# A change to a kernel

A Trainium2 kernel in Tile for eight cores. Each change is traced through the code before it is run; then its result is given, and at the end why.

## The inputs

The reference program's inputs, by name, type and shape, before any split over the cores:

~~~text
L0_attn_in_features: bfloat16 [2, 2048, 256]
L0_attn_q_proj_weight: bfloat16 [256, 256]
L0_attn_k_proj_weight: bfloat16 [256, 256]
L0_attn_v_proj_weight: bfloat16 [256, 256]
L0_attn_o_proj_weight: bfloat16 [256, 256]
L0_ffn_router_DE: bfloat16 [256, 8]
L0_ffn_w_in_shared_FD: bfloat16 [512, 256]
L0_ffn_w_out_shared_DF: bfloat16 [256, 512]
L0_ffn_w_swiglu_FD: bfloat16 [512, 256]
L0_ffn_w_in_eDF: bfloat16 [8, 256, 512]
L0_ffn_w_swiglu_eDF: bfloat16 [8, 256, 512]
L0_ffn_w_out_eFD: bfloat16 [8, 512, 256]
L1_attn_W: bfloat16 [512, 256]
L1_ffn_W1: bfloat16 [1024, 256]
L1_ffn_b1: bfloat16 [1024]
L1_ffn_W2: bfloat16 [256, 1024]
L1_ffn_b2: bfloat16 [256]
~~~

## The kernel

This version passes the check below.

~~~python
import concourse.bass as bass
import concourse.tile as tile
from concourse import mybir
from concourse.masks import make_identity
BF = mybir.dt.bfloat16
F32 = mybir.dt.float32
F16 = mybir.dt.float16
AF = mybir.ActivationFunctionType
OP = mybir.AluOpType
AX = mybir.AxisListType
GROUPS = [list(range(8))]
NEG = -30000.0
EPS = 1e-5
NB = 4
def input_shard_spec():
    return {
        "L0_attn_q_proj_weight": (("core_b", "hbm"), None),
        "L0_attn_k_proj_weight": (("core_b", "hbm"), None),
        "L0_attn_v_proj_weight": (("core_b", "hbm"), None),
    }
class K:
    def __init__(self, tc, ins, outs):
        self.tc, self.nc, self.ins, self.out = tc, tc.nc, ins, outs[0]
    def wt(self, shape, dtype=F32):
        return self.pw.tile(shape, dtype, name="w", tag="w")
    def setup(self):
        nc, tc, ins = self.nc, self.tc, self.ins
        cp = self.cp
        xf = ins["L0_attn_in_features"][:, :, :].rearrange("b s d -> (b s) d")
        self.xf = xf
        pid = nc.sync.partition_id()
        self.pid = pid
        self.xall = [self.sp.tile([128, 4, 256], BF, name=f"xall{i}", tag="n2", bufs=5) for i in range(4)]
        wq = cp.tile([64, 256], BF, name="wq")
        wk = cp.tile([64, 256], BF, name="wk")
        wv = cp.tile([64, 256], BF, name="wv")
        nc.scalar.dma_start(out=wq[:], in_=ins["L0_attn_q_proj_weight"][:, :])
        nc.scalar.dma_start(out=wk[:], in_=ins["L0_attn_k_proj_weight"][:, :])
        nc.scalar.dma_start(out=wv[:], in_=ins["L0_attn_v_proj_weight"][:, :])
        base = (pid // 4) * 2048
        for i in range(4):
            nc.sync.dma_start(
                out=self.xall[i][:],
                in_=xf[bass.ds(base + 512 * i, 512), :].rearrange("(n p) d -> p n d", p=128))
        self.own = base + (pid % 4) * 128
        self.g_pe = (nc.tensor.partition_id() // 4) * 4
        self.g_dve = (nc.vector.partition_id() // 4) * 4
        self.ident = cp.tile([128, 128], BF, name="ident")
        make_identity(nc, self.ident[:])
        self.identf = cp.tile([128, 128], F32, name="identf")
        nc.vector.tensor_copy(self.identf[:], self.ident[:])
        self.ones = cp.tile([128, 128], BF, name="ones")
        nc.vector.memset(self.ones[:], 1.0)
        self.onesf = cp.tile([128, 128], F32, name="onesf")
        nc.vector.memset(self.onesf[:], 1.0)
        self.mhalf = cp.tile([128, 4], F32, name="mhalf")
        nc.vector.memset(self.mhalf[:], -0.5)
        self.selT = cp.tile([128, 4], F32, name="selT")
        nc.vector.tensor_copy(self.selT[:], self.ident[:].rearrange("p (h j) -> p h j", j=32)[:, :, 16])
        self.wqT = cp.tile([128, 2, 128], BF, name="wqT")
        self.wkT = cp.tile([128, 2, 128], BF, name="wkT")
        self.wvT = cp.tile([128, 2, 64], BF, name="wvT")
        nc.vector.memset(self.wqT[:], 0.0)
        nc.vector.memset(self.wkT[:], 0.0)
        for w, dst, sc in ((wq, self.wqT, 0.25), (wk, self.wkT, 1.0), (wv, self.wvT, 1.0)):
            ps = self.wt([128, 2, 64], BF)
            for k in range(2):
                nc.tensor.transpose(ps[:, k, :], w[:, 128 * k:128 * k + 128], self.ident[:64, :64])
            if dst is self.wvT:
                nc.scalar.activation(dst[:], ps[:], AF.Copy)
            else:
                nc.scalar.activation(
                    dst[:].rearrange("p k (h j) -> p k h j", j=32)[:, :, :, 0:16],
                    ps[:].rearrange("p k (h j) -> p k h j", j=16), AF.Copy, scale=sc)
        self.qT = [cp.tile([128, 512], BF, name=f"qT{i}") for i in range(4)]
        self.kT = [cp.tile([128, 512], BF, name=f"kT{i}") for i in range(4)]
        self.On = [cp.tile([128, 8, 128], BF, name=f"On{i}") for i in range(2)]
        for t in self.On:
            nc.gpsimd.memset(t[:], 0.0)
        self.va = [cp.tile([128, 4, 4, 32], BF, name=f"va{i}") for i in range(4)]
        for i in range(4):
            nc.gpsimd.memset(self.va[i][:], 0.0)
            nc.gpsimd.memset(self.va[i][:, :, :, 16:17], 1.0)
    def load_weights(self):
        nc, cp, ins = self.nc, self.cp, self.ins
        wo = cp.tile([128, 2, 256], BF, name="wo")
        nc.sync.dma_start(out=wo[:], in_=ins["L0_attn_o_proj_weight"][:, :].rearrange("(k p) v -> p k v", p=128))
        router = cp.tile([128, 2, 8], BF, name="router")
        nc.sync.dma_start(out=router[:], in_=ins["L0_ffn_router_DE"][:, :].rearrange("(k p) e -> p k e", p=128))
        self.router = router
        self.win, self.wsw, self.wout = [], [], []
        for e in range(8):
            a = cp.tile([128, 2, 512], BF, name=f"win{e}")
            b = cp.tile([128, 2, 512], BF, name=f"wsw{e}")
            c = cp.tile([128, 4, 256], BF, name=f"wout{e}")
            nc.sync.dma_start(out=a[:], in_=ins["L0_ffn_w_in_eDF"][e, :, :].rearrange("(k p) f -> p k f", p=128))
            nc.sync.dma_start(out=b[:], in_=ins["L0_ffn_w_swiglu_eDF"][e, :, :].rearrange("(k p) f -> p k f", p=128))
            nc.sync.dma_start(out=c[:], in_=ins["L0_ffn_w_out_eFD"][e, :, :].rearrange("(k p) d -> p k d", p=128))
            self.win.append(a)
            self.wsw.append(b)
            self.wout.append(c)
        wsi = self.sp.tile([128, 4, 256], BF, name="wsi", tag="n2", bufs=5)
        wss = self.sp.tile([128, 4, 256], BF, name="wss", tag="n2", bufs=5)
        wso = self.sp.tile([128, 2, 512], BF, name="wso", tag="n2", bufs=5)
        nc.sync.dma_start(out=wsi[:], in_=ins["L0_ffn_w_in_shared_FD"][:, :].rearrange("(k p) d -> p k d", p=128))
        nc.sync.dma_start(out=wss[:], in_=ins["L0_ffn_w_swiglu_FD"][:, :].rearrange("(k p) d -> p k d", p=128))
        nc.sync.dma_start(out=wso[:], in_=ins["L0_ffn_w_out_shared_DF"][:, :].rearrange("(k p) f -> p k f", p=128))
        self.wk1 = cp.tile([128, 2, 256], BF, name="wk1")
        wv1 = self.sp.tile([128, 2, 256], BF, name="wv1", tag="n2", bufs=5)
        W = ins["L1_attn_W"]
        nc.sync.dma_start(out=self.wk1[:], in_=W[0:256, :].rearrange("(k p) d -> p k d", p=128))
        nc.sync.dma_start(out=wv1[:], in_=W[256:512, :].rearrange("(k p) d -> p k d", p=128))
        w1 = self.sp.tile([128, 8, 256], BF, name="w1", tag="n4", bufs=2)
        w2 = self.sp.tile([128, 2, 1024], BF, name="w2", tag="n4", bufs=2)
        self.b1 = cp.tile([8, 128], BF, name="b1")
        self.b2 = cp.tile([1, 256], BF, name="b2")
        nc.sync.dma_start(out=w1[:], in_=ins["L1_ffn_W1"][:, :].rearrange("(k p) d -> p k d", p=128))
        nc.sync.dma_start(out=w2[:], in_=ins["L1_ffn_W2"][:, :].rearrange("(k p) f -> p k f", p=128))
        nc.sync.dma_start(out=self.b1[:], in_=ins["L1_ffn_b1"][:].rearrange("(o f) -> o f", o=8))
        nc.sync.dma_start(out=self.b2[:], in_=ins["L1_ffn_b2"][:].rearrange("(o f) -> o f", o=1))
        yield 14000.0
        wop = self.sp.tile([128, 2, 16, 32], BF, name="wop", tag="hT", bufs=1)
        nc.gpsimd.memset(wop[:], 0.0)
        for k in range(2):
            nc.gpsimd.tensor_copy(wop[:, k, :, 0:16], wo[:, k, :].rearrange("p (h j) -> p h j", j=16))
        self.woT = cp.tile([128, 4, 256], BF, name="woT")
        yield self.v("pool", 2000)
        ps = self.wt([128, 4, 256], BF)
        for g in range(4):
            for k in range(2):
                nc.tensor.transpose(ps[:, g, 128 * k:128 * k + 128],
                                    wop[:, k, 4 * g:4 * g + 4, :].rearrange("p h j -> p (h j)"), self.ident[:])
        nc.vector.tensor_copy(self.woT[:], ps[:])
        self.events["wo"] = self.v("dve", 662, self.pe(8 * 60))
        yield 30000.0
        def transposed(src, nk, cols, name, thr=None):
            dst = cp.tile([128, cols // 128, nk * 128], BF, name=name)
            n = cols // 128
            per = min(n, max(1, 1024 // (nk * 128)))
            for c0 in range(0, n, per):
                ps = self.wt([128, per, nk * 128], BF)
                for c in range(c0, c0 + per):
                    for k in range(nk):
                        nc.tensor.transpose(ps[:, c - c0, 128 * k:128 * k + 128],
                                            src[:, k, 128 * c:128 * c + 128], self.ident[:])
                d = dst[:, c0:c0 + per, :]
                if thr is None:
                    nc.vector.tensor_copy(d, ps[:])
                    r = self.v("dve", 662, self.pe(8 * 60))
                else:
                    b = self.sp.tile([128, per, nk * 128], BF, name="qb", tag="qb", bufs=1)
                    nc.vector.tensor_scalar(out=b[:], in0=ps[:], scalar1=thr[:, 1:2], scalar2=None, op0=OP.is_lt)
                    nc.vector.scalar_tensor_tensor(out=d, in0=ps[:], scalar=thr[:, 0:1], in1=b[:],
                                                   op0=OP.is_gt, op1=OP.subtract)
                    r = self.v("dve", 2000, self.pe(8 * 60))
                self.wr = r
                yield r
            return dst
        self.wsiT = yield from transposed(wsi, 4, 256, "wsiT")
        self.wssT = yield from transposed(wss, 4, 256, "wssT")
        self.wsoT = yield from transposed(wso, 2, 512, "wsoT")
        self.events["shared"] = self.wr
        self.wv1T = yield from transposed(wv1, 2, 256, "wv1T")
        self.events["l1w"] = self.wr
        for nm, w in (("1", w1), ("2", w2)):
            wf = w[:].rearrange("p a b -> p (a b)")
            sa = cp.tile([128, 4], F32, name="as" + nm)
            for q in range(4):
                nc.vector.tensor_reduce(out=sa[:, q:q + 1], in_=wf[:, 512 * q:512 * q + 512], axis=AX.X, op=OP.add,
                                        apply_absolute_value=True)
                yield self.v("dve", 600)
            ps = self.wt([128, 4])
            nc.tensor.matmul(ps[:], lhsT=self.onesf[:], rhs=sa[:], start=True, stop=True)
            thr = cp.tile([128, 2], F32, name="thr" + nm)
            tot = cp.tile([128, 1], F32, name="tot" + nm)
            nc.vector.tensor_reduce(out=tot[:], in_=ps[:], axis=AX.X, op=OP.add)
            nc.vector.tensor_scalar(out=thr[:, 0:1], in0=tot[:], scalar1=0.5 / 262144.0, scalar2=0.5 * EPS,
                                    op0=OP.mult, op1=OP.add)
            nc.vector.tensor_scalar(out=thr[:, 1:2], in0=thr[:, 0:1], scalar1=-1.0, scalar2=None, op0=OP.mult)
            yield self.v("dve", 210, self.pe(60))
            if nm == "1":
                self.w1T = yield from transposed(w, 8, 256, "w1T", thr)
            else:
                self.w2T = yield from transposed(w, 2, 1024, "w2T", thr)
        self.events["ffnw"] = self.wr
    def masks(self):
        nc, cp = self.nc, self.cp
        pidp = nc.gpsimd.partition_id()
        off = (3 - (pidp % 4)) * 128
        t1 = self.sp.tile([128, 896], BF, name="t1", tag="D", bufs=1)
        t2 = self.sp.tile([128, 896], BF, name="t2", tag="xe", bufs=1)
        nc.gpsimd.memset(t1[:], 0.0)
        nc.gpsimd.memset(t2[:], 0.0)
        nc.gpsimd.affine_select(out=t1[:], in_=t1[:], compare_op=OP.is_ge, fill=NEG, base=384,
                                pattern=[[-1, 896]], channel_multiplier=1)
        a = t2[:].rearrange("p (r t) -> p r t", t=128)
        nc.gpsimd.affine_select(out=a, in_=a, compare_op=OP.is_ge, fill=NEG, base=384,
                                pattern=[[-128, 7], [1, 128]], channel_multiplier=-1)
        yield self.v("pool", 3000)
        self.m1 = cp.tile([128, 512], BF, name="m1")
        self.m2 = cp.tile([128, 512], BF, name="m2")
        nc.gpsimd.tensor_copy(self.m1[:], t1[:, bass.ds(off, 512)])
        nc.gpsimd.tensor_copy(self.m2[:], t2[:, bass.ds(off, 512)])
        self.events["masks"] = self.v("pool", 1200)
    def v(self, eng, dur, after=0.0):
        s = max(self.clk[eng], after)
        self.clk[eng] = s + dur
        return s + dur + 110.0
    def pe(self, dur, after=0.0):
        return self.v("pe", dur, after)
    def sched(self, threads):
        live = [[p, g, 0.0, None] for p, g in threads]
        while live:
            best = None
            now = self.clk["pe"]
            for th in live:
                if th[3] is not None:
                    if th[3] not in self.events:
                        continue
                    th[2] = max(th[2], self.events[th[3]])
                    th[3] = None
                key = (0, th[0]) if th[2] <= now else (1, th[2], th[0])
                if best is None or key < best[0]:
                    best = (key, th)
            assert best is not None, "no thread can go on"
            th = best[1]
            self.clk["pe"] = max(now, th[2])
            r = next(th[1], self)
            if r is self:
                live.remove(th)
            elif isinstance(r, str):
                th[3] = r
            else:
                th[2] = r
    def qkv(self, i):
        nc = self.nc
        sp = self.sp
        x = self.xall[i]
        st = sp.tile([128, 4, 6], F32, name="lst", bufs=2)
        mv = sp.tile([128, 4, 2], F32, name="lmv", bufs=2)
        rs = sp.tile([128, 4], F32, name="lrs", bufs=2)
        xn = sp.tile([128, 4, 256], BF, name="lxn", bufs=1)
        for t in range(4):
            nc.vector.bn_stats(st[:, t, :], x[:, t, :])
            nc.vector.bn_aggr(mv[:, t, :], st[:, t, :])
            r = self.v("dve", 410)
            if i:
                yield r
        nc.vector.tensor_scalar(out=rs[:], in0=mv[:, :, 1], scalar1=EPS, scalar2=None, op0=OP.add)
        nc.gpsimd.tensor_tensor(out=rs[:], in0=rs[:], in1=self.mhalf[:], op=OP.pow)
        r = self.v("pool", 983, self.v("dve", 70))
        yield r
        for t in range(4):
            if i == 0 or t == 0:
                nc.vector.tensor_scalar(out=xn[:, t, :], in0=x[:, t, :], scalar1=mv[:, t, 0:1],
                                        scalar2=rs[:, t:t + 1], op0=OP.subtract, op1=OP.mult)
                q = self.v("dve", 323, r)
            else:
                nc.gpsimd.tensor_scalar(out=xn[:, t, :], in0=x[:, t, :], scalar1=mv[:, t, 0:1],
                                        scalar2=rs[:, t:t + 1], op0=OP.subtract, op1=OP.mult)
                q = self.v("pool", 1189, r)
        yield q
        ps = self.wt([128, 2, 512], BF)
        for t in range(4):
            for k in range(2):
                nc.tensor.transpose(ps[:, k, 128 * t:128 * t + 128], xn[:, t, 128 * k:128 * k + 128], self.ident[:])
        xnT = sp.tile([128, 2, 512], BF, name="lxnT", bufs=1)
        nc.vector.tensor_copy(xnT[:], ps[:])
        yield self.v("dve", 662, self.pe(8 * 60))
        for w, dst in ((self.wkT, self.kT[i]), (self.wqT, self.qT[i])):
            ps = self.wt([128, 512])
            for k in range(2):
                nc.tensor.matmul(ps[:], lhsT=w[:, k, :], rhs=xnT[:, k, :], start=k == 0, stop=k == 1)
            r = self.pe(2 * 215)
            if i == 0 and dst is self.kT[0]:
                nc.scalar.activation(dst[:], ps[:], AF.Copy)
                r = self.v("act", 478, r)
            else:
                nc.vector.tensor_copy(dst[:], ps[:])
                r = self.v("dve", 598, r)
            if dst is self.kT[i]:
                yield self.clk["pe"]
        self.events["qk%d" % i] = r
        yield self.clk["pe"]
        ps = self.wt([128, 4, 64])
        for t in range(4):
            for k in range(2):
                nc.tensor.matmul(ps[:, t, :], lhsT=xnT[:, k, 128 * t:128 * t + 128], rhs=self.wvT[:, k, :],
                                 start=k == 0, stop=k == 1)
        nc.vector.tensor_copy(self.va[i][:, :, :, 0:16], ps[:].rearrange("p t (h j) -> p t h j", j=16))
        self.events["qkv%d" % i] = self.v("dve", 330, self.pe(8 * 30))
        yield self.clk["pe"]
    def attention(self):
        nc, sp = self.nc, self.sp
        pend = []
        sfree = [0.0, 0.0]
        ofree = 0.0
        def av(item):
            c, kt, P, lo, O, te = item
            for h in range(4):
                nc.tensor.matmul(O[32 * h:32 * h + 32, lo:], lhsT=self.va[kt // 4][:, kt % 4, h, :],
                                 rhs=P[:, h, lo:], start=kt == 0, stop=kt == 4 * c + 3)
            return self.pe((512 - lo) / 1.95 + 109, te)
        for c in range(NB):
            O = self.po.tile([128, 512], F32, name="O", tag="O")
            for kt in range(4 * c + 4):
                if kt == 0:
                    yield "qk%d" % c
                if kt == 4 * c:
                    yield "qkv%d" % c
                lo = max(0, kt * 128 - c * 512)
                kb, ko = kt // 4, (kt % 4) * 128
                P = sp.tile([128, 4, 512], BF, name="P", bufs=3)
                for pair in range(2):
                    yield max(sfree[0], self.clk["pe"])
                    S = self.psS.tile([128, 2, 512], F32, name="S", tag="S")
                    for j in range(2):
                        h = 2 * pair + j
                        nc.tensor.matmul(S[:, j, lo:], lhsT=self.kT[kb][32 * h:32 * h + 32, ko:ko + 128],
                                         rhs=self.qT[c][32 * h:32 * h + 32, lo:], start=True, stop=True)
                    r = self.pe((512 - lo) / 1.95 + 109)
                    nc.scalar.activation(P[:, 2 * pair:2 * pair + 2, lo:], S[:, :, lo:], AF.Exp)
                    r = self.v("act", (512 - lo) * 2 / 1.2 + 55, r)
                    sfree = [sfree[1], r]
                    if pair == 0 and len(pend) > 1:
                        av(pend.pop(0))
                if kt >= 4 * c:
                    nc.gpsimd.affine_select(out=P[:, :, lo:lo + 128], in_=P[:, :, lo:lo + 128], compare_op=OP.is_ge,
                                            fill=0.0, base=0, pattern=[[0, 4], [1, 128]], channel_multiplier=-1)
                    r = self.v("pool", 550, r)
                pend.append((c, kt, P, lo, O, r))
            while pend:
                yield max(pend[0][-1], ofree)
                r = av(pend.pop(0))
            Os = sp.tile([128, 512], F32, name="Os", tag="Os", bufs=1)
            nc.vector.tensor_copy(Os[:], O[:])
            ofree = self.v("dve", 600, r)
            self.Os[c] = Os
            self.events["O%d" % c] = ofree
        self.late = True
    def normalise(self, c):
        nc, tc, sp = self.nc, self.tc, self.sp
        yield "O%d" % c
        Os = self.Os[c]
        ps = self.wt([128, 4, 4])
        for t in range(4):
            nc.tensor.matmul(ps[:, t, :], lhsT=Os[:, 128 * t:128 * t + 128], rhs=self.selT[:], start=True, stop=True)
        rec = sp.tile([128, 4, 4], F32, name="rec", tag="rec", bufs=1)
        nc.vector.reciprocal(rec[:], ps[:])
        rex = sp.tile([128, 4, 4, 32], F32, name="rex", tag="rex", bufs=1)
        nc.vector.tensor_copy(rex[:], rec[:].unsqueeze(3).to_broadcast([128, 4, 4, 32]))
        yield self.v("dve", 350, self.v("dve", 170, self.pe(8 * 131)))
        ps = self.wt([128, 512])
        for t in range(4):
            nc.tensor.matmul(ps[:, 128 * t:128 * t + 128], lhsT=rex[:, t, :, :].rearrange("p h j -> p (h j)"),
                             rhs=self.identf[:], start=True, stop=True)
        On = self.On[c % 2]
        nc.vector.tensor_tensor(out=On[:, bass.ds(self.g_dve, 4), :], in0=Os[:].rearrange("p (r t) -> p r t", r=4),
                                in1=ps[:].rearrange("p (r t) -> p r t", r=4), op=OP.mult)
        r = self.v("dve", 600, self.pe(4 * 270))
        ev = sp.tile([128, 8, 128], BF, name="ev", tag="ev", bufs=2)
        with tc.collective(replica_groups=GROUPS, shared_outs=[ev[:]], sems=1) as cc:
            (rs,) = cc.sems
            n = cc.remote_dma_broadcast_einops(ev[:], On[:], remote_sem=rs, rearrange="R p S f -> S p R f")
            cc.wait_inc(rs, n, acquire=[ev[:]])
        self.ev[c] = ev
        self.events["ev%d" % c] = r + 3000
    def layernorm(self, x, T, nm, after):
        nc, sp = self.nc, self.sp
        st = sp.tile([T, 6], F32, name="st" + nm, tag="st", bufs=4)
        mv = sp.tile([T, 2], F32, name="mv" + nm, tag="mv", bufs=4)
        nc.vector.bn_stats(st[:], x)
        nc.vector.bn_aggr(mv[:], st[:])
        rs = sp.tile([T, 1], F32, name="rs" + nm, tag="rs", bufs=4)
        nc.vector.tensor_scalar(out=rs[:], in0=mv[:, 1:2], scalar1=EPS, scalar2=None, op0=OP.add)
        nc.gpsimd.tensor_tensor(out=rs[:], in0=rs[:], in1=self.mhalf[:T, 0:1], op=OP.pow)
        xn = sp.tile([T, 256], BF, name="xn" + nm, tag="xn" + nm, bufs=2)
        nc.vector.tensor_scalar(out=xn[:], in0=x, scalar1=mv[:, 0:1], scalar2=rs[:], op0=OP.subtract, op1=OP.mult)
        r = self.v("pool", 505, self.v("dve", 700, after))
        return xn, self.v("dve", 323, r)
    def transposeT(self, xn, T, nm):
        nc, sp = self.nc, self.sp
        ps = self.wt([128, 2, T], BF)
        for k in range(2):
            nc.tensor.transpose(ps[:, k, :], xn[:, 128 * k:128 * k + 128], self.ident[:T, :T])
        xT = sp.tile([128, 2, T], BF, name="xT" + nm, tag="xT" + nm, bufs=2)
        nc.vector.tensor_copy(xT[:], ps[:])
        return xT, self.v("dve", 198, self.pe(120))
    def chunk(self, c):
        nc, tc, sp = self.nc, self.tc, self.sp
        T = 128
        if c >= 2:
            yield "x2_%d" % (c - 2)
        else:
            yield "wo"
        xr = sp.tile([T, 256], BF, name="xr", tag="xr", bufs=2)
        nc.sync.dma_start(out=xr[:], in_=self.xf[bass.ds(self.own + 512 * c, 128), :])
        yield "ev%d" % c
        ev = self.ev[c]
        ps = self.wt([T, 256])
        for g in range(4):
            nc.tensor.matmul(ps[:], lhsT=ev[:, bass.ds(self.g_pe + g, 1), :].rearrange("p a t -> p (a t)"),
                             rhs=self.woT[:, g, :], start=g == 0, stop=g == 3)
        x1 = sp.tile([T, 256], F32, name="x1", tag="x1", bufs=2)
        nc.vector.tensor_tensor(out=x1[:], in0=ps[:], in1=xr[:], op=OP.add)
        xn, r = self.layernorm(x1[:], T, "a", self.v("dve", 335, self.pe(4 * 110)))
        yield r
        xT, r = self.transposeT(xn, T, "a")
        yield r
        ps = self.wt([T, 8])
        for k in range(2):
            nc.tensor.matmul(ps[:], lhsT=xT[:, k, :], rhs=self.router[:, k, :], start=k == 0, stop=k == 1)
        sc = sp.tile([T, 8], F32, name="sc", tag="sc", bufs=2)
        th = sp.tile([T, 8], F32, name="th", tag="th", bufs=2)
        top = sp.tile([T, 8], F32, name="top", tag="top", bufs=2)
        nc.vector.tensor_copy(sc[:], ps[:])
        nc.scalar.activation(th[:], sc[:], AF.Tanh, scale=0.5)
        nc.vector.max(out=top[:], in_=sc[:])
        nc.vector.tensor_scalar(out=th[:], in0=th[:], scalar1=0.5, scalar2=0.5, op0=OP.mult, op1=OP.add)
        gt = sp.tile([T, 8], BF, name="gt", tag="gt", bufs=2)
        nc.vector.scalar_tensor_tensor(out=gt[:], in0=sc[:], scalar=top[:, 1:2], in1=th[:], op0=OP.is_ge, op1=OP.mult)
        r = self.v("act", 100, self.v("dve", 73, self.pe(60)))
        self.v("dve", 300, r)
        yield "shared"
        yield "masks"
        yield "acc%d" % c
        D = sp.tile([T, 8, T], BF, name="D", tag="D", bufs=1)
        nc.vector.tensor_tensor(out=D[:], in0=self.ident[:T, :T].unsqueeze(1).to_broadcast([T, 8, T]),
                                in1=gt[:].unsqueeze(2).to_broadcast([T, 8, T]), op=OP.mult)
        rD = self.v("dve", 8 * T * 0.8, r)
        xe = sp.tile([128, 2, 8, T], BF, name="xe", tag="xe", bufs=1)
        Df = D[:].rearrange("p e t -> p (e t)")
        acc = self.pa.tile([T, 256], F32, name="acc", tag="acc")
        first = [True]
        pend = []
        free = [0.0, 0.0]
        def flush():
            hh, es, f0, nf, last, te = pend.pop(0)
            for i, wout in enumerate(es):
                for f in range(nf):
                    nc.tensor.matmul(acc[:], lhsT=hh[:, i, f, :], rhs=wout[:, f0 + f, :], start=first[0],
                                     stop=last and i == len(es) - 1 and f == nf - 1)
                    first[0] = False
            return self.pe(len(es) * nf * 131 + 109, te)
        def unit(es, f0, nf, last):
            ne = len(es)
            if ne * nf * T * 2 <= 512:
                U = self.wt([128, 2, ne, nf, T])
            else:
                U = self.psS.tile([128, 2, ne, nf, T], F32, name="U", tag="S")
            for s in range(2):
                for i, ex in enumerate(es):
                    for f in range(nf):
                        for k in range(2):
                            nc.tensor.matmul(U[:, s, i, f, :],
                                             lhsT=ex[1 + s][:, k, 128 * (f0 + f):128 * (f0 + f) + 128],
                                             rhs=ex[0][:, k, :], start=k == 0, stop=k == 1)
            n = ne * nf * T
            r = self.pe(4 * ne * nf * 66)
            th = sp.tile([128, ne, nf, T], F16, name="uth", tag="uth", bufs=2)
            nc.scalar.activation(th[:], U[:, 0, :, :, :], AF.Tanh, scale=0.5)
            u = sp.tile([128, ne, nf, T], BF, name="uu", tag="uu", bufs=2)
            nc.vector.scalar_tensor_tensor(out=u[:], in0=th[:], scalar=1.0, in1=U[:, 0, :, :, :],
                                           op0=OP.add, op1=OP.mult)
            hh = sp.tile([128, ne, nf, T], BF, name="uh", tag="uh", bufs=4)
            nc.vector.tensor_tensor(out=hh[:], in0=u[:], in1=U[:, 1, :, :, :], op=OP.mult)
            r = self.v("act", n / 1.2 + 51, r)
            r = self.v("dve", 2 * (n * 1.04 + 66), r)
            pend.append((hh, [ex[3] for ex in es], f0, nf, last, r))
            if len(pend) > 2:
                flush()
            t = max(free[0], self.clk["pe"])
            free[0], free[1] = free[1], r
            return max(free[0], self.clk["pe"])
        def experts(lst, last):
            i = 0
            while i < len(lst):
                if self.late and T == 64 and i + 1 < len(lst):
                    yield unit(lst[i:i + 2], 0, 4, last and i + 2 == len(lst))
                    i += 2
                elif self.late or T == 64:
                    yield unit(lst[i:i + 1], 0, 4, last and i + 1 == len(lst))
                    i += 1
                else:
                    for f0 in (0, 2):
                        yield unit(lst[i:i + 1], f0, 2, last and i + 1 == len(lst) and f0 == 2)
                    i += 1
        yield from experts([(xT[:], self.wsiT[:], self.wssT[:], self.wsoT[:])], False)
        w8 = 8 * T
        yield rD
        for k in range(2):
            for s0 in range(0, w8, 512):
                ps = self.wt([128, 512])
                nc.tensor.matmul(ps[:], lhsT=xn[:, 128 * k:128 * k + 128], rhs=Df[:, s0:s0 + 512], start=True, stop=True)
                d = xe[:, k, :, :].rearrange("p e t -> p (e t)")[:, s0:s0 + 512]
                if self.late and k == 0:
                    nc.scalar.activation(d, ps[:], AF.Copy)
                    r = self.v("act", 480, self.pe(263))
                else:
                    nc.vector.tensor_copy(d, ps[:])
                    r = self.v("dve", 598, self.pe(263))
                yield self.clk["pe"]
        yield r
        yield from experts([(xe[:, :, e, :], self.win[e][:], self.wsw[e][:], self.wout[e][:]) for e in range(8)], True)
        while pend:
            yield pend[0][-1]
            r = flush()
        x2 = sp.tile([T, 256], F32, name="x2", tag="x2", bufs=2)
        nc.vector.scalar_tensor_tensor(out=x2[:], in0=acc[:], scalar=0.5, in1=x1[:], op0=OP.mult, op1=OP.add)
        r = self.v("dve", 335, r)
        self.events["x2_%d" % c] = self.events["acc%d" % (c + 1)] = r
        yield "l1w"
        xn, r = self.layernorm(x2[:], T, "b", r)
        yield r
        xT, r = self.transposeT(xn, T, "b")
        x2n = sp.tile([T, 256], F32, name="x2n", tag="x2n", bufs=2)
        nc.gpsimd.tensor_tensor(out=x2n[:], in0=x2[:], in1=xn[:], op=OP.add)
        self.v("pool", 620)
        yield r
        ps = self.wt([T, 256])
        for k in range(2):
            nc.tensor.matmul(ps[:], lhsT=xT[:, k, :], rhs=self.wv1T[:, k, :], start=k == 0, stop=k == 1)
        vv = sp.tile([T, 264], BF, name="vv", tag="vv", bufs=2)
        nc.vector.memset(vv[:, 256:264], 1.0)
        nc.vector.tensor_copy(vv[:, 0:256], ps[:])
        r = self.v("dve", 380, self.pe(220))
        vA = self.lp.tile([T, 8, 264], BF, name=f"vA{c}")
        xTA = self.lp.tile([128, 8, 2, T], BF, name=f"xTA{c}")
        with tc.collective(replica_groups=GROUPS, shared_outs=[vA[:], xTA[:]], sems=2) as cc:
            r1, r2 = cc.sems
            n1 = cc.remote_dma_broadcast_einops(xTA[:].rearrange("p r k t -> p r (k t)"), xT[:].rearrange("p k t -> p (k t)"), remote_sem=r1, repeat="R p f -> S p R f")
            n2 = cc.remote_dma_broadcast_einops(vA[:], vv[:], remote_sem=r2, repeat="R p f -> S p R f")
            cc.wait_inc(r1, n1, acquire=[xTA[:]])
            cc.wait_inc(r2, n2, acquire=[vA[:]])
        self.vA[c], self.xTA[c] = vA, xTA
        rg = r + 5500
        yield self.clk["pe"]
        ps = self.wt([128, 2, T])
        for m in range(2):
            for k in range(2):
                nc.tensor.matmul(ps[:, m, :], lhsT=self.wk1[:, k, 128 * m:128 * m + 128], rhs=xT[:, k, :],
                                 start=k == 0, stop=k == 1)
        qp = sp.tile([128, 2, T], BF, name="qp", tag="qp", bufs=2)
        nc.vector.tensor_copy(qp[:], ps[:])
        r = self.v("dve", 335, self.pe(4 * 55))
        yield "masks"
        yield r
        mx = sp.tile([T, 8], F32, name="mx", tag="mx", bufs=2)
        for c2 in range(c + 1):
            if c2 == c:
                yield rg
            ps = self.wt([T, 512])
            for k in range(2):
                nc.tensor.matmul(ps[:], lhsT=qp[:, k, :], rhs=self.xTA[c2][:, bass.ds(self.g_pe, 4), k, :],
                                 start=k == 0, stop=k == 1 and c2 != c)
            if c2 == c:
                nc.tensor.matmul(ps[:], lhsT=self.ident[:], rhs=self.m1[:], start=False, stop=True)
            nc.vector.tensor_reduce(out=mx[:, c2:c2 + 1], in_=ps[:], axis=AX.X, op=OP.max)
            r = self.v("dve", 600, self.pe(3 * 263))
            yield self.clk["pe"]
        nm = sp.tile([T, 1], F32, name="nm", tag="nm", bufs=2)
        if c:
            nc.vector.tensor_reduce(out=nm[:], in_=mx[:, 0:c + 1], axis=AX.X, op=OP.max)
        else:
            nm = mx
        dm = sp.tile([T, T], BF, name="dm", tag="dm", bufs=2)
        nc.vector.tensor_scalar(out=dm[:], in0=self.ident[:], scalar1=nm[:, 0:1], scalar2=-1.0, op0=OP.mult, op1=OP.mult)
        yield self.v("dve", 260, r)
        if c:
            yield "A%d" % (c - 1)
        PTs = []
        for c2 in range(c + 1):
            ps = self.wt([T, 4, T])
            nc.tensor.matmul(ps[:], lhsT=self.ones[:], rhs=dm[:].unsqueeze(1).to_broadcast([T, 4, T]),
                             start=True, stop=False)
            if c2 == c:
                nc.tensor.matmul(ps[:].rearrange("p r t -> p (r t)"), lhsT=self.ident[:], rhs=self.m2[:],
                                 start=False, stop=False)
            for r_ in range(4):
                for k in range(2):
                    nc.tensor.matmul(ps[:, r_, :],
                                     lhsT=self.xTA[c2][:, bass.ds(self.g_pe + r_, 1), k, :].rearrange("p a t -> p (a t)"),
                                     rhs=qp[:, k, :], start=False, stop=k == 1 and r_ == 3)
            PT = sp.tile([T, 4, T], BF, name="PT", tag="PT", bufs=4)
            nc.scalar.activation(PT[:], ps[:], AF.Exp)
            PTs.append(PT)
            r = self.v("act", 480, self.pe(8 * 66 + 300))
            yield self.clk["pe"]
        yield r
        A = self.wt([T, 264])
        for c2 in range(c + 1):
            for r_ in range(4):
                nc.tensor.matmul(A[:], lhsT=PTs[c2][:, r_, :],
                                 rhs=self.vA[c2][:, bass.ds(self.g_pe + r_, 1), :].rearrange("p a d -> p (a d)"),
                                 start=c2 == 0 and r_ == 0, stop=c2 == c and r_ == 3)
        rec = sp.tile([T, 1], F32, name="rc2", tag="rc2", bufs=2)
        nc.vector.reciprocal(rec[:], A[:, 256:257])
        x3 = sp.tile([T, 256], F32, name="x3", tag="x3", bufs=2)
        nc.vector.scalar_tensor_tensor(out=x3[:], in0=A[:, 0:256], scalar=rec[:], in1=x2n[:], op0=OP.mult, op1=OP.add)
        r = self.v("dve", 500, self.pe((c + 1) * 4 * 135))
        self.events["A%d" % c] = self.clk["pe"]
        xn, r = self.layernorm(x3[:], T, "c", r)
        yield "ffnw"
        yield r
        xT, r = self.transposeT(xn, T, "c")
        yield r
        if c:
            yield "F%d" % (c - 1)
        nf = 512 // T
        hT = sp.tile([128, 8, T], BF, name="hT", tag="hT", bufs=1)
        for f0 in range(0, 8, nf):
            ps = self.wt([128, nf, T])
            nc.tensor.matmul(ps[:], lhsT=self.b1[:], rhs=self.ident[0:8, f0:f0 + nf].unsqueeze(2).to_broadcast([8, nf, T]), start=True, stop=False)
            for f in range(nf):
                fs = slice(128 * (f0 + f), 128 * (f0 + f) + 128)
                for k in range(2):
                    nc.tensor.matmul(ps[:, f, :], lhsT=self.w1T[:, k, fs], rhs=xT[:, k, :], start=False,
                                     stop=k == 1 and f == nf - 1)
            nc.vector.tensor_scalar(out=hT[:, f0:f0 + nf, :], in0=ps[:], scalar1=0.0, scalar2=None, op0=OP.max)
            r = self.v("dve", 598, self.pe(215 + nf * 2 * max(27, T / 2.4)))
            yield self.clk["pe"]
        yield r
        F = self.wt([T, 256])
        nc.tensor.matmul(F[:], lhsT=self.ones[0:1, 0:T], rhs=self.b2[:], start=True, stop=False)
        for f in range(8):
            nc.tensor.matmul(F[:], lhsT=hT[:, f, :], rhs=self.w2T[:, f, :], start=False, stop=f == 7)
        fin = sp.tile([T, 256], BF, name="fin", tag="fin", bufs=2)
        nc.vector.tensor_tensor(out=fin[:], in0=F[:], in1=x3[:], op=OP.add)
        self.v("dve", 335, self.pe(9 * 108))
        self.events["F%d" % c] = self.clk["pe"]
        oa = sp.tile([T, 8, 256], BF, name="oa", tag="n4", bufs=2)
        with tc.collective(replica_groups=GROUPS, shared_outs=[oa[:]], sems=1) as cc:
            (r1,) = cc.sems
            n1 = cc.remote_dma_broadcast_einops(oa[:], fin[:], remote_sem=r1, repeat="R p f -> S p R f")
            cc.wait_inc(r1, n1, acquire=[oa[:]])
        for b in range(2):
            nc.sync.dma_start(out=self.out[b, 512 * c:512 * c + 512, :].rearrange("(r t) d -> t r d", t=128),
                              in_=oa[:, 4 * b:4 * b + 4, :])
        yield self.clk["pe"]
    def emit(self):
        tc = self.tc
        self.ev, self.vA, self.xTA, self.Os = {}, {}, {}, {}
        self.clk = {"pe": 0.0, "act": 0.0, "dve": 0.0, "pool": 0.0}
        self.events = {"acc0": 0.0}
        self.late = False
        with tc.sbuf_pool(name="const", bufs=1) as self.cp, tc.sbuf_pool(name="work", bufs=1) as self.sp, \
                tc.sbuf_pool(name="l1", bufs=1) as self.lp, \
                tc.psum_pool(name="ps", bufs=2) as self.psS, tc.psum_pool(name="po", bufs=1) as self.po, \
                tc.psum_pool(name="pa", bufs=1) as self.pa, tc.psum_pool(name="pw", bufs=2) as self.pw:
            self.setup()
            def chain(*gs):
                for g in gs:
                    yield from g
            with tc.manual_schedule(engines={mybir.EngineType.PE}):
                self.sched([(0, chain(*[self.qkv(i) for i in range(4)])), (2, self.attention()),
                            (6, self.load_weights()), (7, self.masks())]
                           + [(1, self.normalise(c)) for c in range(NB)]
                           + [(3 + 0.1 * c, self.chunk(c)) for c in range(NB)])
def kernel(tc: tile.TileContext, ins: dict, outs: list) -> None:
    K(tc, ins, outs).emit()
~~~

## The check

Each version is built for the chip and then run in the instruction-level simulator with its race detector on. The run must end, and the outputs must be finite and agree with the reference within bounds. A version can fail by a data race, a semaphore race, a deadlock, NaN or inf, wrong values, a read of memory that it has not written, or a refusal by the build. The simulator fills memory that was never written with NaN and refuses most reads of bytes that still belong to an earlier tile. Tile gives a tile its slot at its first write; tiles of one tag take their slots in the order in which the code first writes them, while other ready work may be reordered; a deadlock over slots is found when the kernel is built.

## Change 1, to the kernel above

~~~diff
--- before.py
+++ after.py
@@ -76,11 +76,10 @@
         self.kT = [cp.tile([128, 512], BF, name=f"kT{i}") for i in range(4)]
         self.On = [cp.tile([128, 8, 128], BF, name=f"On{i}") for i in range(2)]
         for t in self.On:
-            nc.gpsimd.memset(t[:], 0.0)
+            nc.vector.memset(t[:], 0.0)
         self.va = [cp.tile([128, 4, 4, 32], BF, name=f"va{i}") for i in range(4)]
         for i in range(4):
-            nc.gpsimd.memset(self.va[i][:], 0.0)
-            nc.gpsimd.memset(self.va[i][:, :, :, 16:17], 1.0)
+            nc.vector.memset(self.va[i][:, :, :, 16:32], 1.0)
     def load_weights(self):
         nc, cp, ins = self.nc, self.cp, self.ins
         wo = cp.tile([128, 2, 256], BF, name="wo")
@@ -120,7 +119,7 @@
         nc.sync.dma_start(out=self.b2[:], in_=ins["L1_ffn_b2"][:].rearrange("(o f) -> o f", o=1))
         yield 14000.0
         wop = self.sp.tile([128, 2, 16, 32], BF, name="wop", tag="hT", bufs=1)
-        nc.gpsimd.memset(wop[:], 0.0)
+        nc.vector.memset(wop[:], 0.0)
         for k in range(2):
             nc.gpsimd.tensor_copy(wop[:, k, :, 0:16], wo[:, k, :].rearrange("p (h j) -> p h j", j=16))
         self.woT = cp.tile([128, 4, 256], BF, name="woT")
@@ -185,6 +184,7 @@
         self.events["ffnw"] = self.wr
     def masks(self):
         nc, cp = self.nc, self.cp
+        yield 30000.0
         pidp = nc.gpsimd.partition_id()
         off = (3 - (pidp % 4)) * 128
         t1 = self.sp.tile([128, 896], BF, name="t1", tag="D", bufs=1)
@@ -251,7 +251,7 @@
         r = self.v("pool", 983, self.v("dve", 70))
         yield r
         for t in range(4):
-            if i == 0 or t == 0:
+            if True:
                 nc.vector.tensor_scalar(out=xn[:, t, :], in0=x[:, t, :], scalar1=mv[:, t, 0:1],
                                         scalar2=rs[:, t:t + 1], op0=OP.subtract, op1=OP.mult)
                 q = self.v("dve", 323, r)
@@ -568,6 +568,8 @@
         yield self.v("dve", 260, r)
         if c:
             yield "A%d" % (c - 1)
+        if c > 1:
+            yield "F%d" % (c - 2)
         PTs = []
         for c2 in range(c + 1):
             ps = self.wt([T, 4, T])
@@ -653,7 +655,7 @@
                     yield from g
             with tc.manual_schedule(engines={mybir.EngineType.PE}):
                 self.sched([(0, chain(*[self.qkv(i) for i in range(4)])), (2, self.attention()),
-                            (6, self.load_weights()), (7, self.masks())]
+                            (2.5, self.load_weights()), (2.6, self.masks())]
                            + [(1, self.normalise(c)) for c in range(NB)]
                            + [(3 + 0.1 * c, self.chunk(c)) for c in range(NB)])
 def kernel(tc: tile.TileContext, ins: dict, outs: list) -> None:
~~~

### Trace

1. The diff, hunk by hunk:
   - `On` memsets move from Pool to DVE.
   - `va` loses its zero fill. `[:, :, :, 16:32]` becomes 1.0, where only column 16 was 1.0 before.
   - The `wop` memset (tag "hT") moves to DVE.
   - `masks` starts with `yield 30000.0`, so t1 (tag "D") and t2 (tag "xe") are written later.
   - In `qkv`, all four `xn[:, t, :]` normalisations go to DVE.
   - `chunk` gains `yield "F%d" % (c - 2)` for c > 1, before the PT loop.
   - Thread priorities: load_weights 6 to 2.5, masks 7 to 2.6.

2. `va` bytes. Tile i is [128,4,4,32]. Columns 16 to 31 come from the memset. Columns 0 to 15 come from `tensor_copy(self.va[i][:, :, :, 0:16], ...)` in qkv(i), over all t and h. Together they cover all 32 columns. Does any read come first? `av` uses va[kt // 4]. Attention yields "qkv%d" at kt == 4*c, and that event is set after the copy is emitted. A pending item is applied only after its own kt has been entered, so block c of va is never read before the copy. No unwritten byte is read.

3. Do ones in columns 17 to 31 change values? O rows 32h+17 to 32h+31 were 0 and now hold the softmax denominator, as row 32h+16 does. `selT` picks column 16 of each block of 32, so `rec` is still 1/denominator. `rex` repeats it over 32 rows, so On rows 16 to 31 become 1.0. The consumer is `rhs=self.woT[:, g, :]`. The woT rows with j >= 16 are transposes of wop columns 16:32. `wop` is memset to 0.0, and only `wop[:, k, :, 0:16]` is overwritten. The extra product is 1 × 0, as it already was for row 16. Everything is finite, so there is no Inf × 0. The values stand.

4. `On`. Is its zero half still written? The memset covers all of [128,8,128], and normalise writes slots g_dve to g_dve+3. On core 0 slots 4 to 7 stay zero. Both writers are now on DVE, and Tile tracks the overlap. The broadcast reads a fully written tile.

5. `wop`. The DVE memset is the first write and takes the "hT" slot. Pool copies follow, across engines, with Tile's semaphore. The next "hT" tile is written in a chunk after `yield "ffnw"`, long after wop's transposes are emitted. Memset and tensor_scalar with bf16 SBUF operands are VectorE work. scalar1 and scalar2 are both fp32, which satisfies the Trainium skill's VectorE rule that two [P,1] scalars share a dtype.

6. DVE `xn`. `lxn` has bufs=1, as before. All four t slices are written, then transposed, so tile i+1 waits for the transposes of tile i. `rs` comes from Pool's pow and is read on DVE, tracked by Tile. The loop's last q is from DVE and only drives the schedule.

7. `masks` delay. Tag "D" holds t1 and then D of each chunk; tag "xe" holds t2 and then xe. Could a chunk write D before t1? A chunk does `yield "masks"` before allocating D. That event is set only after m1 and m2 have been copied out of t1 and t2, so t1 and t2 are first in their tags. Meanwhile chunks 0 and 1 may hold xr, x1 and gt, each with bufs=2. Chunk 2 waits for "x2_0" and chunk 3 for "x2_1", so no third holder appears. `sched` jumps to the earliest time when nothing is ready, so 30000 is always reached.

8. Earlier load_weights against tag "n2" (bufs=5). The writes are xall0 to xall3, wsi, wss, wso, wv1. So wss needs xall0's slot, wso xall1's and wv1 xall2's. The risk is PE being ordered to transpose wv1 before qkv(2) reads xall2. The first segment runs at clock 0 under either priority, since chunks yield events without emitting. The transposes start after `yield 30000.0`. The DVE model for one qkv is about 4×410 + 70 + 4×323 + 662 + 2×598 + 330, near 5.2 µs, plus Pool's 983. With the added latencies that is over 6 µs a trip, so qkv(2) has read its xall2 well before 30 µs. Its thread also has priority 0. The slots free in time, and qkv needs nothing from these DMAs.

9. Tags "n4" and "qb". w1 and w2 fill both n4 slots. oa of chunk 0 comes after "ffnw", when both are consumed. qb is written and read within one load_weights step. The pw tiles (bufs=2) are also filled and drained within a step in load_weights, so promotion strands no PSUM slot.

10. The new wait. Chunk 2 waits for "A1" and "F0"; chunk 3 for "A2" and "F1". Can this close a circle in `sched`? F0 needs "ffnw" and chunk 0 only. F1 needs F0, A0 and ffnw. None needs a later chunk. "ffnw" comes from load_weights, which yields only times. All names are set: `self.events["F%d" % c]` is reached by every chunk. The wait also orders x3 (bufs=2): x3 of chunk 2 is now written after chunk 0's `fin` read.

11. Other two-buffer tags near that point include qp, mx, nm, dm and x2n. While chunk 2 waits it holds one of each and chunk 3 may take the second. Chunk 0's qp must be finished before chunk 2's score matmuls. Chunk 0 has the lower priority number. It needs only rg, about 5.5 µs after its x2. Chunk 2 must first pass "acc2", behind chunk 1's whole nine-expert pass, and then its own. "l1w" follows "shared" by one transposed tile, now at priority 2.5, so chunk 0 is not held back there. PT (bufs=4) is still serialised by "A%d".

12. Priorities 2.5 and 2.6 put load_weights above chunks but below normalise and attention. ev (bufs=2): ev2 waits for chunk 0's matmuls on ev0, and "wo" does not depend on ev. Os, written in attention at priority 2, and rec and rex, written in normalise at priority 1, are untouched. The `late` switch is tested per expert, so either PSUM pool is valid whatever the overlap.

13. Weighing. No certain fault is found. The riskiest new access is the av matmul reading va columns 17 to 31 as ones; `nc.vector.memset(wop[:], 0.0)` closes it through zero woT rows. The residual risk is a slot deadlock from the shifted PE order, which the event chain and the new F wait argue against. The forecast is a pass.

Verdict before the run: it passes the check (chance of passing: 84 in 100).

### Result

The version passed the check.

## Why change 1 passed

A near version deadlocked:

~~~text
concourse.bass_interp.DeadlockException: Deadlock detected!
Tile x3_2654 (needed by I-2655, InstTensorScalarPtr from kernel.py::599) is waiting for a slot of tag 'x3' (without tag= or offset=, a tile's tag is its name) of pool 'work' (bufs=2); all of that tag's slots are held by x3_1797, x3_2268.
If the tiles on a line above must be live at the same time, raise bufs= for their tag or give some of them another tag.
Core 0, ins I-2658, InstBNStats from kernel.py::372 deadlocked waiting for instruction I-2655, InstTensorScalarPtr from kernel.py::599 to complete in instruction I-2658
[cut]
~~~

From that version to this one:

~~~diff
--- before.py
+++ after.py
@@ -569,4 +569,6 @@
         if c:
             yield "A%d" % (c - 1)
+        if c > 1:
+            yield "F%d" % (c - 2)
         PTs = []
         for c2 in range(c + 1):
@@ -654,5 +656,5 @@
             with tc.manual_schedule(engines={mybir.EngineType.PE}):
                 self.sched([(0, chain(*[self.qkv(i) for i in range(4)])), (2, self.attention()),
-                            (6, self.load_weights()), (7, self.masks())]
+                            (2.5, self.load_weights()), (2.6, self.masks())]
                            + [(1, self.normalise(c)) for c in range(NB)]
                            + [(3 + 0.1 * c, self.chunk(c)) for c in range(NB)])
~~~

It was most likely to break at tag "x3" (`bufs=2`). Each chunk writes `x3` after its PT loop and reads it last in `nc.vector.tensor_tensor(out=fin[:], in0=F[:], in1=x3[:], op=OP.add)`, so chunk 2's `x3` needs chunk 0's `fin` to have been able to run.

The near version stopped there: `x3_2654` waited while `x3_1797` and `x3_2268` held both slots. They are likely the tiles of chunks 0 and 1. PE order is fixed by `manual_schedule`. Both chunks can park at `yield "ffnw"`, which load_weights, at priority 6 there, sets last; meanwhile `yield "A%d" % (c - 1)` lets chunk 2 go on. Its later PE work can then be emitted ahead of the matmuls that chunk 0's `fin` needs. The message names the tag and its holders; which PE instruction closes the cycle is cut.

Here `if c > 1: yield "F%d" % (c - 2)` stands before chunk 2's PT matmuls, and "F0" is set only after `fin` is emitted, so chunk 0's reader precedes chunk 2's `x3`; "F1" does the same for chunk 3. The priority 2.5 of load_weights can also bring "ffnw" earlier; no run separates the two edits (not run). The deciding rule, that a tile waits for a slot of its tag, comes from the message.

On a chip. No chip run of this version is shown, and a pass in the simulator leaves that open.

The trace in hindsight. Step 10 decided it: the F wait closes no circle and orders `x3`. Step 7 stands: chunks 0 and 1 can hold xr, x1 and gt during the masks delay, and x1's last reader is x2's own instruction, emitted before "x2_0" lets chunk 2 start. Step 11 is false in "about 5.5 µs after its x2": `rg = r + 5500` counts from the copy into `vv`, which follows a layernorm, a transpose and the value matmuls after x2. The order that step argues does not turn on that number. Step 8's 6 µs a trip rests on the model clock; the pass settles that slot doubt.

To carry over. When a hand-ordered PE schedule lets several chunks overlap, check for each two-buffer tag that chunk c cannot emit past its write before chunk c-2's last reader is emitted; an event wait there closes it.
